# A change to a kernel

A Trainium2 kernel in raw Bass. Each change is traced through the code before it is run; then its result is given, and at the end why.

## The inputs

From the reference program:

~~~python
kernel_name = 'mk_adj_resnorm_d2_adj_r2_12ec9a'
~~~

The reference program's inputs, by name, type and shape:

~~~text
x: float32 [4096, 128]
adj: float32 [4096, 4096]
L0_gnn_gcn_w: float32 [128, 128]
L0_gnn_gcn_b: float32 [128]
L0_gnn_ln_g: float32 [128]
L0_gnn_ln_b: float32 [128]
L0_gnn_w_in: float32 [128, 512]
L0_gnn_conv_w: float32 [256, 4]
L0_gnn_conv_b: float32 [256]
L0_gnn_w_xp: float32 [256, 40]
L0_gnn_w_dt: float32 [8, 256]
L0_gnn_b_dt: float32 [256]
L0_gnn_A_log: float32 [256, 16]
L0_gnn_D_skip: float32 [256]
L0_gnn_w_out: float32 [256, 128]
L1_gnn_x2: float32 [4096, 128]
L1_gnn_eps1: float32 [1]
L1_gnn_eps2: float32 [1]
L1_gnn_W1: float32 [3, 128, 128]
L1_gnn_b1: float32 [3, 128]
L1_gnn_W2: float32 [3, 128, 128]
L1_gnn_b2: float32 [3, 128]
L1_gnn_Wm: float32 [128, 256]
L1_gnn_bm: float32 [128]
~~~

## The kernel

This version passes the check below. Parts that the changes do not touch are left out, as marked.

~~~python
import concourse.bass as bass
from concourse import mybir
from contextlib import ExitStack
F32 = mybir.dt.float32
ALU = mybir.AluOpType
ACT = mybir.ActivationFunctionType
P = 128
N = 4096
D = 128
T = 512
NC = N // T
JT = T // P
G = 2
S = 16
R = 8
KC = 4
HALO = KC - 1
L = 3
NBLK = N // T
RING = 4
SLOTS = 4
SLOTS_C = 3
AHEAD = 2
KEEP = 5
EPS = 1e-5
LOG_EXP = "natural_log_exp_and_others"
ROW_B = 16
PACK = {}
_at = 0
for _n, _w in (("gcn_w", D), ("w_in", 4 * P), ("w_xp", G * (R + 2 * S)), ("w_out", G * D),
               ("W1", L * D), ("W2", L * D), ("Wm", 2 * D),
# ... lines 32 to 34 left out
    _at += _w
PACK_W = _at
HALVES = {"one": (0, 1), "x": (0,), "x2": (1,)}
RAMP = [("x", 0, k) for k in range(NBLK)]
FILL_BLOCKS = [("x", 1, k) for k in range(NBLK)]
FILL = {"gcn": 3, "cen": 3, "var": 5, "in_x": 13, "x_proj": 3, "dt0": 5}
_ones = [("one", n, k) for n in range(2, NC) for k in range(NBLK)]
_pairs = [[("two", m, k), ("two", m + 1, k)] for m in (0, 2, 4) for k in range(NBLK)]
_late = {6: [("x2", 0, k) for k in range(NBLK)], 7: [("x2", 1, k) for k in range(NBLK)]}
X2_ROWS = (2, 3, 4, 5, 6, 7, 0, 1)
def chunk_blocks(c):
    if c < 2:
        return _ones[10 * c:10 * (c + 1)]
    if c < 5:
        ones = _ones[20 + 8 * (c - 2):20 + 8 * (c - 1)]
        p, q = _pairs[2 * (c - 2)], _pairs[2 * (c - 2) + 1]
        if c == 2:
            return ones[:7] + p + ones[7:] + q
        return ones[:1] + p + ones[1:6] + q + ones[6:]
    if c == 5:
        p = _pairs[6:12]
        return _ones[44:45] + p[0] + _ones[45:] + p[1] + p[2] + p[3] + p[4] + p[5]
    p, x2 = _pairs[12 + 6 * (c - 6):18 + 6 * (c - 6)], _late[c]
    out = []
    for q in range(4):
        out = out + x2[2 * q:2 * q + 2] + p[q]
    return out + p[4] + p[5]
AFTER_BLOCKS = [("two", 6, k) for k in range(NBLK)]
AFTER = len(AFTER_BLOCKS)
TAIL_BLOCKS = [("two", NC - 1, k) for k in range(NBLK)]
LOADS = RAMP + FILL_BLOCKS
FIRST = []
for _c in range(NC):
    FIRST.append(len(LOADS))
    LOADS = LOADS + chunk_blocks(_c)
AFTER_AT = len(LOADS)
LOADS = LOADS + AFTER_BLOCKS
TAIL_AT = len(LOADS)
LOADS = LOADS + TAIL_BLOCKS
assert len(set(LOADS)) == len(LOADS) == 2 * NC * NBLK + 2 * NBLK
TWOS = [i for i, blk in enumerate(LOADS) if blk[0] == "two"]
def opens(i):
    return LOADS[i][1] not in (1, 3, 5)
def closes(i):
    return LOADS[i][1] not in (0, 2, 4)
SUM_OF = {}
# ... lines 81 to 84 left out
BANK = {}
# ... lines 86 to 97 left out
def sum_before(no):
    return max([q for q in range(no) if BANK[q] == BANK[no]], default=-1)
def origin(c):
    return 2 if c == 0 else 4
def mlps(c):
    if c == 0:
        return []
    if c < NC - 1:
        return [(c - 1, 12)]
    return [(6, 3), (7, 13)]
def chain_steps(c):
    table = {}
    def put(unit, half, name, n):
        table.setdefault((unit, half), []).append((name, n))
    put(0, 1, "z", c)
    if c:
        put(2, 0, "out", c - 1)
    for q, at in mlps(c):
        put(at, 0, "mlp0", q)
        put(at, 1, "mlp1", q)
        put(at + 1, 0, "mlp2", q)
        put(at + 1, 1, "mlp3", q)
    if c + 1 < NC:
        o = origin(c)
        put(o - 1, 1, "gcn", c + 1)
        put(o, 1, "cen", c + 1)
        put(o + 1, 0, "var", c + 1)
        put(o + 2, 0, "in_x", c + 1)
        put(o + 4, 1, "x_proj", c + 1)
        put(o + 5, 0, "dt1", c + 1)
        put(o + 5, 1, "dt0", c + 1)
    return table
COST = {"z": 2, "out": 2, "in_x": 2, "x_proj": 2}
def spread_blocks(c):
    table = chain_steps(c)
    blocks = range(FIRST[c], FIRST[c] + len(chunk_blocks(c)))
    tiles = [(i, jt, 2 if LOADS[i][0] == "one" else 1) for i in blocks for jt in range(JT)]
    fixed = [sum(COST.get(name, 1) for name, _ in table.get((u, h), ())) for u in range(S) for h in range(2)]
    share = (sum(t[2] for t in tiles) + sum(fixed)) / (2 * S)
    done, at, units = 0.0, 0, []
    for slot in range(2 * S):
        done += fixed[slot]
        segment = []
        while at < len(tiles) and (done + tiles[at][2] / 2 <= share * (slot + 1) or slot == 2 * S - 1):
            i, jt, cost = tiles[at]
            if segment and segment[-1][0] == i:
                segment[-1] = (i, segment[-1][1], jt + 1)
            else:
                segment.append((i, jt, jt + 1))
            done += cost
            at += 1
        units.append(segment)
    return [[units[2 * u], units[2 * u + 1]] for u in range(S)]
BLOCKS = [spread_blocks(c) for c in range(NC)]
UNIT_OF = {i: (c, u) for c in range(NC) for u in range(S) for h in range(2) for i, lo, hi in BLOCKS[c][u][h] if hi == JT}
def last_block(n, half):
    return max(i for i, blk in enumerate(LOADS) if blk[0] in HALVES and blk[1:] == (n, NBLK - 1)
               and half in HALVES[blk[0]])
def sums_added(c, unit):
    return sum(1 for i in TWOS if closes(i) and i in UNIT_OF and UNIT_OF[i] < (c, unit))
def sums_here(c, unit):
    before = (c, unit - 1) if unit else (c - 1, S - 1)
    return [i for i in TWOS if closes(i) and UNIT_OF.get(i) == before]
def two_layer_graph_kernel(nc, blocks, x_d, x2_d, pack_d, w_dt_d, eps1_d, eps2_d, bm_d, rows_d, out_d):
    ctx = ExitStack()
    with ctx:
        def sb(name, shape, dt=F32):
            return ctx.enter_context(nc.sbuf_tensor(name, shape, dt))
        def pb(name, shape=(P, T)):
            return ctx.enter_context(nc.psum_tensor(name, list(shape), F32))
        def sem(name):
            return ctx.enter_context(nc.semaphore(name))
        x_s = sb("x_s", [P, N // P, D])
        x2_s = sb("x2_s", [P, N // P, D])
        ring = sb("ring", [P, RING, JT, T])
# ... lines 173 to 189 left out
        dbc = sb("dbc", [P, T])
# ... lines 191 to 193 left out
        mv = sb("mv", [P, 2, JT, 2])
        rstd = sb("rstd", [P, 2, JT])
# ... lines 196 to 198 left out
        wx3 = sb("wx3", [P, G, P])
        w_dt = sb("w_dt", [P, G * P])
        A = sb("A", [P, G, S])
        mean_w = sb("mean_w", [P, P])
        cen_w = sb("cen_w", [P, P])
        one_row = sb("one_row", [P, 1])
# ... lines 205 to 210 left out
        def w(name):
            return pack[:, PACK[name][0]:PACK[name][1]]
        gcn_w, w_in = w("gcn_w"), w("w_in")
        w_xp = w("w_xp").rearrange("p (g n) -> p g n", g=G)
# ... lines 215 to 223 left out
        p_two = pb("p_two")
        p_dA = [pb("p_dA0"), pb("p_dA1")]
        p_h = pb("p_h", (P, G, T))
        p_m = pb("p_m")
        p_m4 = p_m[:, :].rearrange("p (t n) -> p t n", t=JT)
        bm_tiles = bm[:, :].rearrange("p (t n) -> p t n", t=1).to_broadcast([P, JT, D])
        def both(row):
            return row.rearrange("p (g t) -> p g t", g=1).to_broadcast([P, G, T])
        s_pack, s_wdt, s_consts_in = sem("s_pack"), sem("s_wdt"), sem("s_consts_in")
        s_xs = [sem(f"s_xs{i}") for i in range(NBLK)]
        s_x2s = [sem(f"s_x2s{i}") for i in range(NBLK)]
        s_zero, s_A = sem("s_zero"), sem("s_A")
        s_mean_w, s_cen_w, s_wx3, s_scales = (sem(n) for n in ("s_mean_w", "s_cen_w", "s_wx3", "s_scales"))
        s_gw, s_bxzp, s_wp, s_win, s_bias = (sem(n) for n in ("s_gw", "s_bxzp", "s_wp", "s_win", "s_bias"))
        s_tile = [sem(f"s_tile{i}") for i in range(JT)]
        s_blk = [sem(f"s_blk{i}") for i in range(RING)]
# ... lines 240 to 251 left out
        s_dbcp, s_dbc = sem("s_dbcp"), sem("s_dbc")
        s_dtp, s_abs, s_sp, s_dt, s_dtu, s_yinit = (sem(n) for n in (
            "s_dtp", "s_abs", "s_sp", "s_dt", "s_dtu", "s_yinit"))
        s_yg, s_o, s_r, s_stats, s_aggr, s_rv, s_shift, s_x1 = (sem(n) for n in (
            "s_yg", "s_o", "s_r", "s_stats", "s_aggr", "s_rv", "s_shift", "s_x1"))
        s_mm2, s_mr2, s_res0, s_res1, s_two_add = (sem(n) for n in ("s_mm2", "s_mr2", "s_res0", "s_res1", "s_two_add"))
        s_l, s_f, s_mg, s_fr, s_fst, s_fv, s_fin = (sem(n) for n in (
            "s_l", "s_f", "s_mg", "s_fr", "s_fst", "s_fv", "s_fin"))
        s_out = [sem("s_out0"), sem("s_out1")]
        def wait(eng, s, value):
            if value > 0:
                eng.wait_ge(s, value)
        def filled(i):
            return s_blk[i % RING], 16 * (i // RING + (i % RING > 0))
        def sum_bank(i):
            return {"two": p_two, "x": p_x, "x2": p_x2}[BANK[SUM_OF[i]]]
        def mb4(k):
            return mb[:, k, :].rearrange("p (t n) -> p t n", t=JT)
        def last_r(k):
            return prod[:, k % 2, 0, :].rearrange("p (t n) -> p t n", t=JT)
        def fcount(k, l):
            done = 0
            for t in range(NC + 5):
                for ll in (2, 1, 0):
                    kk = t - 1 - ll
                    if 0 <= kk < NC:
                        done += 1
                        if (kk, ll) == (k, l):
                            return done
            return 0
        def layer_bank(l):
            return (p_dA[0][:, :], p_dA[1][:, :], p_h[:, 0, :])[l]
        def merge_bank(k):
            return (p_h[:, 1, :], p_m[:, :])[k % 2].rearrange("p (t n) -> p t n", t=JT)
        block = ctx.enter_context(nc.Block())
        @block.sync
        def _(sp_):
            def load(i):
                kind, m, k = LOADS[i]
                wait(sp_, s_blk_used, i - RING + 1)
                src = blocks[k, m] if kind == "two" else blocks[m, k]
                sp_.dma_start(ring[:, i % RING, :, :], src).then_inc(s_blk[i % RING], 16)
            for jt in range(JT):
                sp_.dma_start(x_s[:, jt, :], x_d[0, :, jt]).then_inc(s_tile[jt], 16)
                sp_.dma_start(ring[:, 0, jt, :], blocks[0, 0, :, jt]).then_inc(s_tile[jt], 16)
            for k in range(1, NBLK):
                sp_.dma_start(x_s[:, JT * k:JT * (k + 1), :], x_d[k]).then_inc(s_xs[k], 16)
                load(k)
                if k == 4:
                    sp_.dma_start(pack[:, :], pack_d).then_inc(s_pack, 16)
            sp_.dma_start(w_dt[0:R + 1, :], w_dt_d).then_inc(s_wdt, 16)
            sp_.dma_start(scale1[:, :], eps1_d).then_inc(s_consts_in, 16)
            sp_.dma_start(scale2[:, :], eps2_d).then_inc(s_consts_in, 16)
            sp_.dma_start(bm[:, :], bm_d).then_inc(s_consts_in, 16)
            for k in range(NBLK):
                load(NBLK + k)
                sp_.dma_start(x2_s[:, JT * k:JT * (k + 1), :], x2_d[k]).then_inc(s_x2s[k], 16)
            for i in range(2 * NBLK, len(LOADS)):
                load(i)
            for k in range(NC):
                sp_.wait_ge(s_fin, k + 1)
                sp_.dma_start(out_d[k], mb4(k % 2)).then_inc(s_out[k % 2], 16)
            for q in range(2):
                sp_.wait_ge(s_out[q], 16 * (NC // 2))
        @block.tensor
        def _(pe):
            def one(i, lo, hi):
                kind, n, k = LOADS[i]
                if lo == 0 and i:
                    pe.wait_ge(*filled(i))
                for half in HALVES[kind]:
                    bank, tiles = ((p_x, x_s), (p_x2, x2_s))[half]
                    if k == 0 and lo == 0:
                        if half == 0:
                            wait(pe, s_ax, n)
                        else:
                            wait(pe, s_ax2, X2_ROWS.index(n))
                            if n < 2:
                                pe.wait_ge(s_two_add, 2 + max(q for q in BANK if BANK[q] == "x2"
                                                              and q < SUM_OF[min(t for t in TWOS if t > i)]))
                    if half == 1 and i < FIRST[1]:
                        pe.wait_ge(s_x2s[k], 16)
                    for jt in range(lo, hi):
                        j = JT * k + jt
                        last = pe.matmul(bank[:, :], tiles[:, j, :], ring[:, i % RING, jt, :],
                                         start=j == 0, stop=j == N // P - 1)
                    if k == NBLK - 1 and hi == JT and half == 0 and kind == "one":
                        last.then_inc(s_px, 1)
                if hi == JT:
                    last.then_inc(s_blk_used, 1)
            def two(i, lo, hi):
                kind, m, k = LOADS[i]
                no = SUM_OF[i]
                if lo == 0:
                    pe.wait_ge(s_x1, m + 1)
                    if opens(i):
                        pe.wait_ge(s_two_add, 2 + sum_before(no))
                        if BANK[no] == "x":
                            pe.wait_ge(s_ax, NC)
                        elif BANK[no] == "x2":
                            pe.wait_ge(s_ax2, NC - 2 if i < FIRST[6] else NC - 1 if i < FIRST[7] else NC)
                    pe.wait_ge(*filled(i))
                for jt in range(lo, hi):
                    last = pe.matmul(sum_bank(i)[:, :], x1[:, m % KEEP, jt, :], ring[:, i % RING, jt, :],
                                     start=jt == 0 and opens(i), stop=jt == JT - 1 and closes(i))
                if hi == JT:
                    last.then_inc(s_blk_used, 1)
            def adjacency(c, unit, half):
                for i, lo, hi in BLOCKS[c][unit][half]:
                    if LOADS[i][0] in HALVES:
                        one(i, lo, hi)
                    else:
                        if lo == 0 and opens(i) and BANK[SUM_OF[i]] == "two":
                            pe.wait_ge(s_zcopy, G * (c + 1))
                            if unit > origin(c) and c + 1 < NC:
                                pe.wait_ge(s_dt, G * (c + 1) + 1)
                        two(i, lo, hi)
            def step(name, n):
# ... lines 370 to 391 left out
                elif name == "z":
                    pe.wait_ge(s_dt, G * (n + 1))
                    wait(pe, s_res0, n - 1)
                    pe.matmul(p_m[:, :], w_in[:, P * G:P * (G + 1)], hr[:, :], start=True, stop=True).then_inc(s_z, 1)
                    pe.wait_ge(s_two_add, 1 + sums_added(n, 0))
                    pe.matmul(p_two[:, :], w_in[:, P * (G + 1):P * (G + 2)], hr[:, :],
                              start=True, stop=True).then_inc(s_z, 1)
                elif name == "x_proj":
                    pe.wait_ge(s_u, G * (n + 1))
                    for g in range(G):
                        last = pe.matmul(p_m[:, :], wx3[:, g, :], u[:, g, :], start=g == 0, stop=g == G - 1)
                    last.then_inc(s_dbcp, 1)
                elif name == "dt1":
                    pe.wait_ge(s_dbc, n + 1)
                    pe.matmul(p_two[:, :], w_dt[0:R + 1, P:2 * P], dbc[0:R + 1, :],
                              start=True, stop=True).then_inc(s_dtp, 1)
                elif name == "dt0":
                    pe.wait_ge(s_dbc, n + 1)
                    pe.matmul(p_m[:, :], w_dt[0:R + 1, 0:P], dbc[0:R + 1, :],
                              start=True, stop=True).then_inc(s_dtp, 1)
                elif name == "out":
                    pe.wait_ge(s_yg, n + 1)
                    if n < NC - 1:
# ... lines 415 to 417 left out
                    for t in range(JT):
                        for g in range(G):
                            last = pe.matmul(p_m4[:, t, :], y[:, n % 2, g, P * t:P * (t + 1)], w_out[:, g, :],
                                             start=g == 0, stop=g == G - 1)
                    last.then_inc(s_o, 1)
                elif name == "mlp0":
                    pe.wait_ge(s_ax2, n + 1)
# ... lines 425 to 448 left out
            for q in range(2 * G):
                last = pe.matmul(p_h[:, 1, q:q + 1], w_in[:, P * q:P * (q + 1)], w("ln_b"), start=True, stop=True)
            last.then_inc(s_bxzp, 1)
            pe.wait_ge(s_wx3, 1)
            pe.wait_ge(s_mean_w, 1)
            pe.wait_ge(s_wdt, 16)
            tile = 0
            for name in ("gcn", "cen", "var", "in_x", "x_proj", "dt1", "dt0"):
                step(name, 0)
                if name == "gcn":
                    pe.wait_ge(s_cen_w, 1)
                    pe.wait_ge(s_gw, 1)
                    pe.matmul(p_h[:, 0, :], cen_w[:, :], u[:, 0, :], start=True, stop=True).then_inc(s_wp, 1)
                for _ in range(FILL.get(name, 0)):
                    one(NBLK + tile // JT, tile % JT, tile % JT + 1)
# ... lines 464 to 500 left out
        def _(act):
            def decay(c, unit):
                i = S * c + unit
                if unit == 0:
                    act.wait_ge(s_dt, G * (c + 1))
                for g in range(G):
                    wait(act, s_scan, G * (i - 1) + g + 1)
                    act.activation(p_dA[g][:, :], dt_[:, c % 2, g, :], ACT.Exp,
                                   scale=A[:, g, unit:unit + 1]).then_inc(s_dA, 1)
            def spread_row(i):
                c, unit = i // S, i % S
                if unit == 0:
                    act.wait_ge(s_rows, 16 * (c + 1))
                wait(act, s_bmul, i - SLOTS + 1)
                act.dma_start(spread[:, i % SLOTS, :],
                              rows_d[c % 2, unit:unit + 1, :].to_broadcast([P, T])).then_inc(s_spread[i % SLOTS], 16)
            def spread_row_C(i):
                c, unit = i // S, i % S
                if unit == 0:
                    act.wait_ge(s_rows, 16 * (c + 1))
                wait(act, s_cmul, i - SLOTS_C + 1)
                act.dma_start(spread_C[:, i % SLOTS_C, :], rows_d[c % 2, S + unit:S + unit + 1, :].to_broadcast([P, T])
                              ).then_inc(s_spread_C[i % SLOTS_C], 16)
            def take_x(n):
                if n < 2:
                    act.wait_ge(s_blk_used, last_block(n, 0) + 1)
                else:
                    act.wait_ge(s_px, n - 1)
                wait(act, s_gcn, n - 1)
                act.activation(ax[:, n % 2, :], p_x[:, :], ACT.Copy).then_inc(s_ax, 1)
            def take_x2(n):
                q = X2_ROWS.index(n)
                act.wait_ge(s_blk_used, last_block(n, 1) + 1)
                wait(act, s_mm2, 4 * (q - 2) + 1)
                act.activation(ax2[:, q % 2, :], p_x2[:, :], ACT.Copy).then_inc(s_ax2, 1)
            def step(name, n):
# ... lines 537 to 582 left out
                elif name == "x_proj":
                    act.wait_ge(s_dbcp, n + 1)
                    wait(act, s_dtp, G * n)
                    wait(act, s_rows, 16 * n)
                    wait(act, s_x1, n - 1)
                    act.activation(dbc[0:64, :], p_m[0:64, :], ACT.Identity, bias=one_row[0:64, :]).then_inc(s_dbc, 1)
                    act.wait_ge(s_dbc, n + 1)
                    act.dma_start(rows_d[b], dbc[ROW_B:ROW_B + 2 * S, :]).then_inc(s_rows, 16)
                elif name == "softplus":
                    for q, (g, bank) in enumerate(((1, p_two), (0, p_m))):
                        act.wait_ge(s_dtp, G * n + q + 1)
                        act.activation(dt_[:, b, g, :], bank[:, :], ACT.Abs).then_inc(s_abs, 1)
                    act.wait_ge(s_abs, 3 * n + 2)
                    act.activation(dt_[:, b, :, :], dt_[:, b, :, :], ACT.Exp, scale=-1.0).then_inc(s_abs, 1)
                    act.wait_ge(s_abs, 3 * n + 3)
                    act.activation(dt_[:, b, :, :], dt_[:, b, :, :], ACT.Ln, bias=1.0).then_inc(s_sp, 1)
                elif name == "y_init":
                    wait(act, s_o, n - 1)
# ... lines 601 to 626 left out
            def steps_of(c):
                table = {}
                def put(unit, name, n):
                    table.setdefault(unit, []).append((name, n))
# ... lines 631 to 633 left out
                if c == NC - 1:
                    put(2, "silu_gate", c)
                    put(2, "log_exp", c)
                for q, at in mlps(c):
                    put(at, "mlp0", q)
                    put(at, "mlp1", q)
                    put(at + 1, "mlp2", q)
                if c + 1 < NC:
                    o = origin(c)
                    put(o - 1, "gcn", c + 1)
# ... lines 644 to 673 left out
            for c in range(NC):
                table = steps_of(c)
                for unit in range(S):
# ... lines 677 to 685 left out
                    for name, n in table.get(unit, ()):
                        step(name, n)
                    for n in range(NC):
                        if n >= 2 and UNIT_OF[last_block(n, 0)] == (c, unit):
                            take_x(n)
                        if UNIT_OF[last_block(n, 1)] == (c, unit):
                            take_x2(n)
            step("x1", NC - 1)
            for t in range(NC + 5):
                for l, dst in ((2, sq[:, :]), (1, ax[:, 1, :]), (0, hr[:, :])):
                    k = t - 1 - l
                    if 0 <= k < NC:
                        act.wait_ge(s_l, fcount(k, l))
                        if l == 2:
                            wait(act, s_mg, k)
                        act.activation(dst, layer_bank(l), ACT.Relu, bias=b1[:, l:l + 1],
                                       scale=scale1[:, :] if l == 0 else 1.0).then_inc(s_f, 1)
# ... lines 703 to 710 left out
        def _(dve):
            def scans(c, unit):
                i = S * c + unit
                dve.wait_ge(s_bmul, i + 1)
                wait(dve, s_cmul, i)
                wait(dve, s_state, i)
                for g in range(G):
                    dve.wait_ge(s_dA, G * i + g + 1)
                    first = 0.0 if c == 0 else state[:, unit, g:g + 1]
                    dve.tensor_tensor_scan(p_h[:, g, :], p_dA[g][:, :], bh[:, i % 3, g, :], first,
                                           ALU.mult, ALU.add).then_inc(s_scan, 1)
            def times_C(c, unit):
                i = S * c + unit
                wait(dve, s_acc, i - 1)
                dve.wait_ge(s_spread_C[i % SLOTS_C], 16 * (i // SLOTS_C + 1))
                dve.wait_ge(s_scan, G * (i + 1))
                dve.tensor_copy(state[:, unit, :], p_h[:, :, T - 1]).then_inc(s_state, 1)
                dve.tensor_tensor(prod[:, i % 2, :, :], p_h[:, :, :], both(spread_C[:, i % SLOTS_C, :]),
                                  ALU.mult).then_inc(s_cmul, 1)
            def taps(n, g):
                bank = (p_m, p_two)[g]
                dve.wait_ge(s_xcv, G * n + g + 1)
                for k in range(KC - 1):
                    if k:
                        dve.wait_ge(s_tap, (KC - 2) * (G * n + g) + k)
                    dve.scalar_tensor_tensor(out=bank[:, :], in0=xcv[:, g, k:k + T], scalar=conv_w[:, g, k:k + 1],
                                             in1=bank[:, :], op0=ALU.mult, op1=ALU.add
                                             ).then_inc(s_tap if k < KC - 2 else s_conv, 1)
            def add_sum(i):
                k = LOADS[i][2]
                dve.wait_ge(s_blk_used, i + 1)
                dve.tensor_tensor(acc2[:, T * k:T * (k + 1)], sum_bank(i)[:, :], acc2[:, T * k:T * (k + 1)],
                                  ALU.add).then_inc(s_two_add, 1)
            def statistics(src, s_st, n):
                for t in range(JT):
                    last = dve.bn_stats(bn6[:, t, :], src[:, t, :])
                last.then_inc(s_st, 1)
                dve.wait_ge(s_st, 2 * n + 1)
            def aggregate(s_st, b):
                for t in range(JT):
                    last = dve.bn_aggr(mv[:, b, t, :], bn6[:, t, :])
                return last
            def step(name, n):
                b = n % 2
                if name == "var":
                    dve.wait_ge(s_rs, n + 1)
                    dve.tensor_tensor(hr[:, :], hr[:, :], p_m[:, :], ALU.mult).then_inc(s_h, 1)
                elif name in ("taps0", "taps1"):
                    taps(n, int(name[4]))
                elif name == "dt_sum":
                    dve.wait_ge(s_sp, n + 1)
                    for g, bank in ((1, p_two), (0, p_m)):
                        dve.scalar_tensor_tensor(out=dt_[:, b, g, :], in0=bank[:, :], scalar=0.0, in1=dt_[:, b, g, :],
                                                 op0=ALU.max, op1=ALU.add).then_inc(s_dt, 1)
                elif name == "out":
                    dve.wait_ge(s_o, n + 1)
                    wait(dve, s_dtp, G * min(n + 1, NC))
                    dve.tensor_tensor(r4, p_m4, x_s[:, JT * n:JT * (n + 1), :], ALU.add).then_inc(s_r, 1)
                    dve.wait_ge(s_r, n + 1)
                    statistics(r4, s_stats, n)
                    aggregate(s_stats, b).then_inc(s_aggr, 1)
                    dve.wait_ge(s_aggr, n + 1)
                    dve.tensor_scalar(nmean[:, :], mv[:, b, :, 0], -1.0, None, ALU.mult).then_inc(s_stats, 1)
                elif name == "mlp3":
                    rows = X2_ROWS[n]
                    tiles = resid[:, JT * rows:JT * (rows + 1), :]
                    dve.wait_ge(s_mm2, 4 * n + 4)
                    if rows < 2:
                        dve.wait_ge(s_res1, rows + 1)
                        dve.tensor_tensor(tiles, p_m4, tiles, ALU.add).then_inc(s_res0, 1)
                    else:
                        dve.tensor_tensor(tiles, p_m4, bm_tiles, ALU.add).then_inc(s_res0, 1)
            def steps_of(c):
                table = {}
                def put(unit, place, name, n):
                    table.setdefault((unit, place), []).append((name, n))
                if c:
                    put(3, 0, "out", c - 1)
                for q, at in mlps(c):
                    if at + 2 < S:
                        put(at + 2, 0, "mlp3", q)
                    else:
                        put(at + 1, 1, "mlp3", q)
                if c + 1 < NC:
                    o = origin(c)
                    put(o + 2, 0, "var", c + 1)
# ... lines 797 to 801 left out
            dve.wait_ge(s_pack, 16)
            dve.tensor_scalar(u[:, 0, :], w_in, w("ln_g"), None, ALU.mult).then_inc(s_gw, 1)
            dve.wait_ge(s_bxzp, 1)
            dve.tensor_copy(b_xz[:, :], p_h[:, 1, 0:2 * G]).then_inc(s_bias, 1)
# ... lines 806 to 843 left out
            dve.wait_ge(s_res1, NC - 1)
            tiles = resid[:, JT * (NC - 1):JT * NC, :]
            dve.tensor_tensor(tiles, tiles, x1[:, (NC - 1) % KEEP, :, :], ALU.add).then_inc(s_res1, 1)
            for t in range(NC + 6):
                if t < NC:
                    add_sum(TAIL_AT + t)
                k = t - 4
                if 0 <= k < NC:
                    wait(dve, s_fin, k - 1)
                    dve.wait_ge(s_res1, NC if k == NC - 1 else k + 1)
                    dve.wait_ge(s_mg, k + 1)
                    dve.tensor_tensor(last_r(k), merge_bank(k), resid[:, JT * k:JT * (k + 1), :],
                                      ALU.add).then_inc(s_fr, 1)
                    dve.wait_ge(s_fr, k + 1)
                    statistics(last_r(k), s_fst, k)
                    aggregate(s_fst, k % 2).then_inc(s_fst, 1)
                k = t - 5
                if 0 <= k < NC:
                    if k >= 2:
                        dve.wait_ge(s_out[k % 2], 16 * (k // 2))
                    dve.wait_ge(s_fv, 2 * k + 2)
                    for q in range(JT):
                        last = dve.tensor_scalar(mb4(k % 2)[:, q, :], last_r(k)[:, q, :], mv[:, k % 2, q, 0:1],
                                                 rstd[:, k % 2, q:q + 1], ALU.subtract, ALU.mult)
                    last.then_inc(s_fin, 1)
        @block.gpsimd
        def _(pool):
            def times_B(i):
                c, unit = i // S, i % S
                if unit == 0:
                    pool.wait_ge(s_dtu, c + 1)
                wait(pool, s_scan, G * (i - 2))
                pool.wait_ge(s_spread[i % SLOTS], 16 * (i // SLOTS + 1))
                pool.tensor_tensor(bh[:, i % 3, :, :], both(spread[:, i % SLOTS, :]), dtu[:, c % 2, :, :],
                                   ALU.mult).then_inc(s_bmul, 1)
            def add_product(i):
                c, unit = i // S, i % S
                if unit == 0:
                    pool.wait_ge(s_yinit, G * (c + 1))
                pool.wait_ge(s_cmul, i + 1)
                wait(pool, s_acc, i)
                pool.tensor_tensor(y[:, c % 2, :, :], y[:, c % 2, :, :], prod[:, i % 2, :, :],
                                   ALU.add).then_inc(s_acc, 1)
            def step(name, n):
                b = n % 2
                if name == "dtu":
                    pool.wait_ge(s_dt, G * (n + 1))
                    pool.wait_ge(s_u, G * (n + 1))
                    pool.tensor_tensor(dtu[:, b, :, :], dt_[:, b, :, :], u[:, :, :], ALU.mult).then_inc(s_dtu, 1)
                elif name == "gate_y":
                    pool.wait_ge(s_acc, S * (n + 1))
                    pool.wait_ge(s_gate, n + 1)
                    pool.tensor_tensor(y[:, b, :, :], y[:, b, :, :], gate[:, :, :], ALU.mult).then_inc(s_yg, 1)
                elif name == "resid":
                    pool.wait_ge(s_x1, n + 1)
                    tiles = resid[:, JT * n:JT * (n + 1), :]
                    if n < 2:
                        pool.wait_ge(s_consts_in, 48)
                        pool.tensor_tensor(tiles, bm_tiles, x1[:, n % KEEP, :, :], ALU.add).then_inc(s_res1, 1)
                    else:
                        pool.wait_ge(s_res0, n - 1)
                        pool.tensor_tensor(tiles, tiles, x1[:, n % KEEP, :, :], ALU.add).then_inc(s_res1, 1)
            pool.memset(xcv[:, :, 0:HALO], 0.0)
            pool.memset(one_row[:, :], 0.0)
            pool.memset(cen_w[:, :], -1.0 / D)
            pool.memset(wx3[:, :, :], 0.0).then_inc(s_zero, 1)
            pool.wait_ge(s_zero, 1)
            pool.affine_select(out=cen_w[:, :], in_=cen_w[:, :], compare_op=ALU.not_equal, fill=1.0 - 1.0 / D,
                               base=0, pattern=[[-1, P]], channel_multiplier=1).then_inc(s_cen_w, 1)
            pool.affine_select(out=one_row[:, :], in_=one_row[:, :], compare_op=ALU.not_equal, fill=1.0,
                               base=-R, pattern=[[0, 1]], channel_multiplier=1)
            pool.memset(mean_w[:, :], 1.0 / D).then_inc(s_mean_w, 1)
            pool.memset(acc2[:, :], 0.0).then_inc(s_two_add, 1)
            pool.wait_ge(s_pack, 16)
            pool.tensor_copy(wx3[:, :, 0:R], w_xp[:, :, 0:R])
            pool.tensor_copy(wx3[:, :, ROW_B:ROW_B + S], w_xp[:, :, R:R + S])
            pool.tensor_copy(wx3[:, :, ROW_B + S:ROW_B + 2 * S], w_xp[:, :, R + S:R + 2 * S]).then_inc(s_wx3, 1)
            step("dtu", 0)
            for i in range(AHEAD):
# ... lines 923 to 933 left out
                        times_B(i + AHEAD)
                    if unit == 5 and c:
                        step("resid", c - 1)
def kernel(**inputs):
    import numpy as np
    import concourse.bacc as bacc
    from concourse.bass_utils import run_bass_kernel_spmd as run
    a = {k.replace("L0_gnn_", "").replace("L1_gnn_", ""): np.asarray(v) for k, v in inputs.items()}
    def rows(m):
        m = m.reshape(m.shape[0], -1)
        return m.reshape(-1, P, m.shape[1]).transpose(1, 0, 2).reshape(P, -1)
    parts = {
        "gcn_w": a["gcn_w"], "w_in": a["w_in"], "w_xp": rows(a["w_xp"]), "w_out": rows(a["w_out"]),
        "W1": a["W1"].transpose(2, 0, 1).reshape(D, -1), "W2": a["W2"].transpose(2, 0, 1).reshape(D, -1),
        "Wm": rows(a["Wm"].T), "gcn_b": rows(a["gcn_b"]), "ln_g": rows(a["ln_g"]), "ln_b": rows(a["ln_b"]),
        "conv_w": rows(a["conv_w"]), "conv_b": rows(a["conv_b"]),
        "D_skip": rows(a["D_skip"]), "A_log": rows(a["A_log"]), "b1": a["b1"].T, "b2": a["b2"].T,
    }
    adj = a["adj"].reshape(NC, T, NBLK, JT, P).transpose(0, 2, 4, 3, 1)
    x, x2 = (a[n].reshape(NC, JT, P, D).transpose(0, 2, 1, 3) for n in ("x", "x2"))
    arrays = {
        "adj_blocks": np.ascontiguousarray(adj),
        "x_tiles": np.ascontiguousarray(x), "x2_tiles": np.ascontiguousarray(x2),
        "pack_w": np.ascontiguousarray(np.concatenate([parts[n] for n in PACK], axis=1)),
        "w_dt_rows": np.ascontiguousarray(np.concatenate([a["w_dt"], a["b_dt"].reshape(1, -1)], axis=0)),
        "eps1_in": np.ascontiguousarray(a["eps1"]), "eps2_in": np.ascontiguousarray(a["eps2"]),
        "bm_in": np.ascontiguousarray(a["bm"]),
    }
    nc = bacc.Bacc("TRN2", target_bir_lowering=False, num_devices=1)
    d = {k: nc.dram_tensor(k, v.shape, F32, kind="ExternalInput").ap() for k, v in arrays.items()}
    out = nc.dram_tensor("out_tiles", (NC, P, JT, D), F32, kind="ExternalOutput").ap()
    def spread(ap):
        return ap.rearrange("(a n) -> a n", a=1).to_broadcast([P, ap.shape[0]])
    rows_d = nc.dram_tensor("bc_rows", (2, 2 * S, T), F32, kind="Internal").ap()
    two_layer_graph_kernel(nc, d["adj_blocks"], d["x_tiles"], d["x2_tiles"], d["pack_w"], d["w_dt_rows"],
                           spread(d["eps1_in"]), spread(d["eps2_in"]), spread(d["bm_in"]), rows_d, out)
    res = run(nc, [arrays], core_ids=[0])
    got = res.results[0]["out_tiles"]
    return np.ascontiguousarray(got.transpose(0, 2, 1, 3).reshape(N, D))
~~~

## The check

Each version is built for the chip and then run in the instruction-level simulator with its race detector on. The run must end, and the outputs must be finite and agree with the reference within bounds. A version can fail by a data race, a semaphore race, a deadlock, NaN or inf, wrong values, a read of memory that it has not written, or a refusal by the build. The simulator fills memory that was never written with NaN and refuses most reads of bytes that still belong to an earlier tile.

## Change 1, to the kernel above

~~~diff
--- before.py
+++ after.py
@@ -25,6 +25,7 @@
 EPS = 1e-5
 LOG_EXP = "natural_log_exp_and_others"
 ROW_B = 16
+ROW_DT = (0, 64)
 PACK = {}
 _at = 0
 for _n, _w in (("gcn_w", D), ("w_in", 4 * P), ("w_xp", G * (R + 2 * S)), ("w_out", G * D),
@@ -35,9 +36,15 @@
     _at += _w
 PACK_W = _at
 HALVES = {"one": (0, 1), "x": (0,), "x2": (1,)}
+def block_steps(blk):
+    kind, n, k = blk
+    if kind == "two":
+        return [(0, jt) for jt in range(JT)]
+    halves = HALVES[kind][::-1] if (kind, n, k) == ("one", 2, 0) else HALVES[kind]
+    return [(half, jt) for half in halves for jt in range(JT)]
 RAMP = [("x", 0, k) for k in range(NBLK)]
 FILL_BLOCKS = [("x", 1, k) for k in range(NBLK)]
-FILL = {"gcn": 3, "cen": 3, "var": 5, "in_x": 13, "x_proj": 3, "dt0": 5}
+FILL = {"gcn": 3, "cen": 3, "var": 5, "in_x": 13, "x_proj": 3, "dt": 5}
 _ones = [("one", n, k) for n in range(2, NC) for k in range(NBLK)]
 _pairs = [[("two", m, k), ("two", m + 1, k)] for m in (0, 2, 4) for k in range(NBLK)]
 _late = {6: [("x2", 0, k) for k in range(NBLK)], 7: [("x2", 1, k) for k in range(NBLK)]}
@@ -98,13 +105,13 @@
 def sum_before(no):
     return max([q for q in range(no) if BANK[q] == BANK[no]], default=-1)
 def origin(c):
-    return 2 if c == 0 else 4
+    return 3 if c == 0 else 4
 def mlps(c):
     if c == 0:
         return []
     if c < NC - 1:
-        return [(c - 1, 12)]
-    return [(6, 3), (7, 13)]
+        return [(c - 1, (24, 25, 26, 27))]
+    return [(6, (6, 8, 10, 12)), (7, (26, 27, 28, 29))]
 def chain_steps(c):
     table = {}
     def put(unit, half, name, n):
@@ -112,11 +119,9 @@
     put(0, 1, "z", c)
     if c:
         put(2, 0, "out", c - 1)
-    for q, at in mlps(c):
-        put(at, 0, "mlp0", q)
-        put(at, 1, "mlp1", q)
-        put(at + 1, 0, "mlp2", q)
-        put(at + 1, 1, "mlp3", q)
+    for q, halves in mlps(c):
+        for l, at in enumerate(halves):
+            put(at // 2, at % 2, f"mlp{l}", q)
     if c + 1 < NC:
         o = origin(c)
         put(o - 1, 1, "gcn", c + 1)
@@ -124,35 +129,40 @@
         put(o + 1, 0, "var", c + 1)
         put(o + 2, 0, "in_x", c + 1)
         put(o + 4, 1, "x_proj", c + 1)
-        put(o + 5, 0, "dt1", c + 1)
-        put(o + 5, 1, "dt0", c + 1)
+        put(o + 5, 0, "dt", c + 1)
     return table
 COST = {"z": 2, "out": 2, "in_x": 2, "x_proj": 2}
 def spread_blocks(c):
     table = chain_steps(c)
     blocks = range(FIRST[c], FIRST[c] + len(chunk_blocks(c)))
-    tiles = [(i, jt, 2 if LOADS[i][0] == "one" else 1) for i in blocks for jt in range(JT)]
+    parts = [(i, q) for i in blocks for q in range(len(block_steps(LOADS[i])))]
     fixed = [sum(COST.get(name, 1) for name, _ in table.get((u, h), ())) for u in range(S) for h in range(2)]
-    share = (sum(t[2] for t in tiles) + sum(fixed)) / (2 * S)
+    share = (len(parts) + sum(fixed)) / (2 * S)
     done, at, units = 0.0, 0, []
     for slot in range(2 * S):
         done += fixed[slot]
         segment = []
-        while at < len(tiles) and (done + tiles[at][2] / 2 <= share * (slot + 1) or slot == 2 * S - 1):
-            i, jt, cost = tiles[at]
+        while at < len(parts) and (done + 0.5 <= share * (slot + 1) or slot == 2 * S - 1):
+            i, q = parts[at]
             if segment and segment[-1][0] == i:
-                segment[-1] = (i, segment[-1][1], jt + 1)
+                segment[-1] = (i, segment[-1][1], q + 1)
             else:
-                segment.append((i, jt, jt + 1))
-            done += cost
+                segment.append((i, q, q + 1))
+            done += 1
             at += 1
         units.append(segment)
     return [[units[2 * u], units[2 * u + 1]] for u in range(S)]
 BLOCKS = [spread_blocks(c) for c in range(NC)]
-UNIT_OF = {i: (c, u) for c in range(NC) for u in range(S) for h in range(2) for i, lo, hi in BLOCKS[c][u][h] if hi == JT}
+def unit_of(i, q):
+    return next(((c, u) for c in range(NC) for u in range(S) for h in range(2)
+                 for b, lo, hi in BLOCKS[c][u][h] if b == i and lo <= q < hi), None)
+UNIT_OF = {i: unit_of(i, len(block_steps(LOADS[i])) - 1) for i in range(FIRST[0], FIRST[-1] + len(chunk_blocks(NC - 1)))}
 def last_block(n, half):
     return max(i for i, blk in enumerate(LOADS) if blk[0] in HALVES and blk[1:] == (n, NBLK - 1)
                and half in HALVES[blk[0]])
+def rows_complete(n, half):
+    i = last_block(n, half)
+    return unit_of(i, block_steps(LOADS[i]).index((half, JT - 1)))
 def sums_added(c, unit):
     return sum(1 for i in TWOS if closes(i) and i in UNIT_OF and UNIT_OF[i] < (c, unit))
 def sums_here(c, unit):
@@ -233,7 +243,8 @@
         s_xs = [sem(f"s_xs{i}") for i in range(NBLK)]
         s_x2s = [sem(f"s_x2s{i}") for i in range(NBLK)]
         s_zero, s_A = sem("s_zero"), sem("s_A")
-        s_mean_w, s_cen_w, s_wx3, s_scales = (sem(n) for n in ("s_mean_w", "s_cen_w", "s_wx3", "s_scales"))
+        s_mean_w, s_cen_w, s_wx3, s_scales, s_one_row = (sem(n) for n in (
+            "s_mean_w", "s_cen_w", "s_wx3", "s_scales", "s_one_row"))
         s_gw, s_bxzp, s_wp, s_win, s_bias = (sem(n) for n in ("s_gw", "s_bxzp", "s_wp", "s_win", "s_bias"))
         s_tile = [sem(f"s_tile{i}") for i in range(JT)]
         s_blk = [sem(f"s_blk{i}") for i in range(RING)]
@@ -279,6 +290,14 @@
                         if (kk, ll) == (k, l):
                             return done
             return 0
+        def normalise(eng, k):
+            if k >= 2:
+                eng.wait_ge(s_out[k % 2], 16 * (k // 2))
+            eng.wait_ge(s_fv, 2 * k + 2)
+            for q in range(JT):
+                last = eng.tensor_scalar(mb4(k % 2)[:, q, :], last_r(k)[:, q, :], mv[:, k % 2, q, 0:1],
+                                         rstd[:, k % 2, q:q + 1], ALU.subtract, ALU.mult)
+            last.then_inc(s_fin, 1)
         def layer_bank(l):
             return (p_dA[0][:, :], p_dA[1][:, :], p_h[:, 0, :])[l]
         def merge_bank(k):
@@ -299,7 +318,8 @@
                 load(k)
                 if k == 4:
                     sp_.dma_start(pack[:, :], pack_d).then_inc(s_pack, 16)
-            sp_.dma_start(w_dt[0:R + 1, :], w_dt_d).then_inc(s_wdt, 16)
+            for row in ROW_DT:
+                sp_.dma_start(w_dt[row:row + R + 1, :], w_dt_d).then_inc(s_wdt, 16)
             sp_.dma_start(scale1[:, :], eps1_d).then_inc(s_consts_in, 16)
             sp_.dma_start(scale2[:, :], eps2_d).then_inc(s_consts_in, 16)
             sp_.dma_start(bm[:, :], bm_d).then_inc(s_consts_in, 16)
@@ -319,9 +339,9 @@
                 kind, n, k = LOADS[i]
                 if lo == 0 and i:
                     pe.wait_ge(*filled(i))
-                for half in HALVES[kind]:
+                for half, jt in block_steps(LOADS[i])[lo:hi]:
                     bank, tiles = ((p_x, x_s), (p_x2, x2_s))[half]
-                    if k == 0 and lo == 0:
+                    if k == 0 and jt == 0:
                         if half == 0:
                             wait(pe, s_ax, n)
                         else:
@@ -329,15 +349,14 @@
                             if n < 2:
                                 pe.wait_ge(s_two_add, 2 + max(q for q in BANK if BANK[q] == "x2"
                                                               and q < SUM_OF[min(t for t in TWOS if t > i)]))
-                    if half == 1 and i < FIRST[1]:
+                    if half == 1 and jt == 0 and i < FIRST[1]:
                         pe.wait_ge(s_x2s[k], 16)
-                    for jt in range(lo, hi):
-                        j = JT * k + jt
-                        last = pe.matmul(bank[:, :], tiles[:, j, :], ring[:, i % RING, jt, :],
-                                         start=j == 0, stop=j == N // P - 1)
-                    if k == NBLK - 1 and hi == JT and half == 0 and kind == "one":
+                    j = JT * k + jt
+                    last = pe.matmul(bank[:, :], tiles[:, j, :], ring[:, i % RING, jt, :],
+                                     start=j == 0, stop=j == N // P - 1)
+                    if kind == "one" and half == 0 and j == N // P - 1:
                         last.then_inc(s_px, 1)
-                if hi == JT:
+                if hi == len(block_steps(LOADS[i])):
                     last.then_inc(s_blk_used, 1)
             def two(i, lo, hi):
                 kind, m, k = LOADS[i]
@@ -401,14 +420,12 @@
                     for g in range(G):
                         last = pe.matmul(p_m[:, :], wx3[:, g, :], u[:, g, :], start=g == 0, stop=g == G - 1)
                     last.then_inc(s_dbcp, 1)
-                elif name == "dt1":
+                elif name == "dt":
                     pe.wait_ge(s_dbc, n + 1)
-                    pe.matmul(p_two[:, :], w_dt[0:R + 1, P:2 * P], dbc[0:R + 1, :],
-                              start=True, stop=True).then_inc(s_dtp, 1)
-                elif name == "dt0":
-                    pe.wait_ge(s_dbc, n + 1)
-                    pe.matmul(p_m[:, :], w_dt[0:R + 1, 0:P], dbc[0:R + 1, :],
-                              start=True, stop=True).then_inc(s_dtp, 1)
+                    for g, bank in ((1, p_two), (0, p_m)):
+                        rows = slice(ROW_DT[g], ROW_DT[g] + R + 1)
+                        pe.matmul(bank[:, :], w_dt[rows, P * g:P * (g + 1)], dbc[rows, :],
+                                  start=True, stop=True).then_inc(s_dtp, 1)
                 elif name == "out":
                     pe.wait_ge(s_yg, n + 1)
                     if n < NC - 1:
@@ -451,9 +468,9 @@
             last.then_inc(s_bxzp, 1)
             pe.wait_ge(s_wx3, 1)
             pe.wait_ge(s_mean_w, 1)
-            pe.wait_ge(s_wdt, 16)
+            pe.wait_ge(s_wdt, 32)
             tile = 0
-            for name in ("gcn", "cen", "var", "in_x", "x_proj", "dt1", "dt0"):
+            for name in ("gcn", "cen", "var", "in_x", "x_proj", "dt"):
                 step(name, 0)
                 if name == "gcn":
                     pe.wait_ge(s_cen_w, 1)
@@ -585,7 +602,7 @@
                     wait(act, s_dtp, G * n)
                     wait(act, s_rows, 16 * n)
                     wait(act, s_x1, n - 1)
-                    act.activation(dbc[0:64, :], p_m[0:64, :], ACT.Identity, bias=one_row[0:64, :]).then_inc(s_dbc, 1)
+                    act.activation(dbc[:, :], p_m[:, :], ACT.Identity, bias=one_row[:, :]).then_inc(s_dbc, 1)
                     act.wait_ge(s_dbc, n + 1)
                     act.dma_start(rows_d[b], dbc[ROW_B:ROW_B + 2 * S, :]).then_inc(s_rows, 16)
                 elif name == "softplus":
@@ -634,10 +651,9 @@
                 if c == NC - 1:
                     put(2, "silu_gate", c)
                     put(2, "log_exp", c)
-                for q, at in mlps(c):
-                    put(at, "mlp0", q)
-                    put(at, "mlp1", q)
-                    put(at + 1, "mlp2", q)
+                for q, halves in mlps(c):
+                    for l, at in enumerate(halves[:L]):
+                        put(at // 2, f"mlp{l}", q)
                 if c + 1 < NC:
                     o = origin(c)
                     put(o - 1, "gcn", c + 1)
@@ -686,9 +702,9 @@
                     for name, n in table.get(unit, ()):
                         step(name, n)
                     for n in range(NC):
-                        if n >= 2 and UNIT_OF[last_block(n, 0)] == (c, unit):
+                        if n >= 2 and rows_complete(n, 0) == (c, unit):
                             take_x(n)
-                        if UNIT_OF[last_block(n, 1)] == (c, unit):
+                        if rows_complete(n, 1) == (c, unit):
                             take_x2(n)
             step("x1", NC - 1)
             for t in range(NC + 5):
@@ -786,11 +802,9 @@
                     table.setdefault((unit, place), []).append((name, n))
                 if c:
                     put(3, 0, "out", c - 1)
-                for q, at in mlps(c):
-                    if at + 2 < S:
-                        put(at + 2, 0, "mlp3", q)
-                    else:
-                        put(at + 1, 1, "mlp3", q)
+                for q, halves in mlps(c):
+                    unit = halves[L] // 2
+                    put(min(unit + 1, S - 1), int(unit == S - 1), "mlp3", q)
                 if c + 1 < NC:
                     o = origin(c)
                     put(o + 2, 0, "var", c + 1)
@@ -844,7 +858,7 @@
             dve.wait_ge(s_res1, NC - 1)
             tiles = resid[:, JT * (NC - 1):JT * NC, :]
             dve.tensor_tensor(tiles, tiles, x1[:, (NC - 1) % KEEP, :, :], ALU.add).then_inc(s_res1, 1)
-            for t in range(NC + 6):
+            for t in range(NC + 4):
                 if t < NC:
                     add_sum(TAIL_AT + t)
                 k = t - 4
@@ -857,15 +871,7 @@
                     dve.wait_ge(s_fr, k + 1)
                     statistics(last_r(k), s_fst, k)
                     aggregate(s_fst, k % 2).then_inc(s_fst, 1)
-                k = t - 5
-                if 0 <= k < NC:
-                    if k >= 2:
-                        dve.wait_ge(s_out[k % 2], 16 * (k // 2))
-                    dve.wait_ge(s_fv, 2 * k + 2)
-                    for q in range(JT):
-                        last = dve.tensor_scalar(mb4(k % 2)[:, q, :], last_r(k)[:, q, :], mv[:, k % 2, q, 0:1],
-                                                 rstd[:, k % 2, q:q + 1], ALU.subtract, ALU.mult)
-                    last.then_inc(s_fin, 1)
+            normalise(dve, NC - 1)
         @block.gpsimd
         def _(pool):
             def times_B(i):
@@ -910,12 +916,15 @@
             pool.wait_ge(s_zero, 1)
             pool.affine_select(out=cen_w[:, :], in_=cen_w[:, :], compare_op=ALU.not_equal, fill=1.0 - 1.0 / D,
                                base=0, pattern=[[-1, P]], channel_multiplier=1).then_inc(s_cen_w, 1)
-            pool.affine_select(out=one_row[:, :], in_=one_row[:, :], compare_op=ALU.not_equal, fill=1.0,
-                               base=-R, pattern=[[0, 1]], channel_multiplier=1)
+            for q, row in enumerate(ROW_DT):
+                wait(pool, s_one_row, q)
+                pool.affine_select(out=one_row[:, :], in_=one_row[:, :], compare_op=ALU.not_equal, fill=1.0,
+                                   base=-(row + R), pattern=[[0, 1]], channel_multiplier=1).then_inc(s_one_row, 1)
             pool.memset(mean_w[:, :], 1.0 / D).then_inc(s_mean_w, 1)
             pool.memset(acc2[:, :], 0.0).then_inc(s_two_add, 1)
             pool.wait_ge(s_pack, 16)
-            pool.tensor_copy(wx3[:, :, 0:R], w_xp[:, :, 0:R])
+            for row in ROW_DT:
+                pool.tensor_copy(wx3[:, :, row:row + R], w_xp[:, :, 0:R])
             pool.tensor_copy(wx3[:, :, ROW_B:ROW_B + S], w_xp[:, :, R:R + S])
             pool.tensor_copy(wx3[:, :, ROW_B + S:ROW_B + 2 * S], w_xp[:, :, R + S:R + 2 * S]).then_inc(s_wx3, 1)
             step("dtu", 0)
@@ -934,6 +943,8 @@
                         times_B(i + AHEAD)
                     if unit == 5 and c:
                         step("resid", c - 1)
+            for k in range(NC - 1):
+                normalise(pool, k)
 def kernel(**inputs):
     import numpy as np
     import concourse.bacc as bacc
~~~

### Trace

1. Hunks in order.
- `ROW_DT = (0, 64)`: second copy of the dt rows in `w_dt`, `wx3`, `one_row`, `dbc`.
- `block_steps`: an ordered list of (half, jt) per block, reversed for ("one", 2, 0). `FILL` has "dt" for "dt0".
- `origin(0)` 2 to 3; `mlps` gives half-slots; `chain_steps` merges dt1/dt0.
- `spread_blocks`, `unit_of`, `UNIT_OF`, `rows_complete`: placement by single matmul.
- New `s_one_row`; `normalise(eng, k)` on `mb`, `prod`, `mv`, `rstd`, `s_fin`.
- `w_dt` loaded twice on `s_wdt`, wait 32.
- `one` walks parts; `s_px`, `s_blk_used` moved.
- `dt` matmuls into `p_two` and `p_m`; the `dbc` activation covers 128 rows.
- ACT and DVE tables follow; `take_x`/`take_x2` use `rows_complete`.
- DVE tail runs to NC + 4, then `normalise(dve, NC - 1)`; Pool gets `normalise(pool, k)` for k = 0..6.
- Pool fills `one_row` twice and copies `w_xp` into `wx3` twice.

2. Does the copy at 64 hold right values? `wx3` columns 64..71 receive `w_xp[:, :, 0:R]`; columns 16..47 hold B and C, so nothing overlaps. `base=-(row + R)` puts ones at partitions 8 and 72. `dbc` rows 64..72 thus equal rows 0..8, and `w_dt[64:73]` receives the same 9 DRAM rows. The second select waits for `s_one_row` 1 before rereading `one_row`, and both precede the `s_wx3` increment that PE awaits.

3. Are the dt matmuls legal? Operands start at partitions 64 and 0, both permitted row-tile positions, and the outputs go to different banks, `p_two` and `p_m`. The Trainium skill's PSUM page makes only different row tiles in the same bank a hazard. Order g=1, then g=0 matches `softplus`, which expects `p_two` at G*n+1 and `p_m` at G*n+2. The widened `dbc` write keeps waits `s_dtp` and `s_rows`. `s_wdt` reaches 32 only when both loads land.

4. Does `one` still count correctly? An "x" block has 4 parts, a "one" block 8. The fill calls use `tile % JT`, and FILL sums to 3+3+5+13+3+5 = 32 = 8 blocks of 4. Block 16, reversed, runs half 1 first: row 2 has `X2_ROWS.index(2)` = 0, so no wait; it takes `s_x2s[0]` at jt 0. Half 0 then waits `s_ax` 2. `s_px` rides on half 0's j = 31, while the block's last part is half 1, so no matmul carries both increments. A "two" block still ends at 4.

5. Can the new placement deadlock at a "two" opening? The danger is an opening in the `two` bank between unit 5 and the dt step at unit 9, because it waits for `s_dt` from a later PE step. Chunk 6 had 80 parts plus 17 fixed, share 3.031; now 16, share 3.0. The second pair starts after 24 parts: slot 9 needs 24+6+0.5 = 30.5, above both 30.3 and 30.0, so slot 10 (unit 5) in both versions. Chunk 5's second pair starts after 40: slot 16 needs 40+9+0.5 = 49.5, under 51.5 and 51.0, the same slot. Chunk 3's opens after 8 parts near slot 3, and the next after 56, past unit 9. The `BANK` assignment is left out; these openings do not move into the dangerous range.

6. Do the mlp moves keep order? (24, 25, 26, 27) is units 12, 12, 13, 13 as before, and mlp3 on DVE stays at 14. In chunk 7, q = 6 becomes units 3, 4, 5, 6 with DVE at 7; q = 7 gives 13, 13, 14, 14 with DVE at 15. `s_res0` still rises in q order. Step bodies are partly left out; nothing printed breaks.

7. Is `take_x` or `take_x2` earlier than its data? `take_x` waits `s_px` n-1, raised by the last half-0 matmul; `take_x2` still waits for the whole block. Both close on these waits.

8. Is `normalise` legal on Pool? `mb`, `prod`, `mv` and `rstd` are SBUF, so the ban on PSUM does not apply. Each Pool trip waits `s_fv` 2k+2 and, from k = 2, `s_out[k % 2]` 16*(k//2). DVE's overwrite of `prod` slot k%2 and `mv[k%2]` waits `s_fin` k-1; for k = 2 that is 1, Pool's k = 0 done. For k = 7 it is 6, Pool's k = 0..5 done.

9. Who can raise `s_fin` to each value? Formerly one engine raised it in k order. Now Pool raises seven times and DVE once. The sync queue uses `sp_.wait_ge(s_fin, k + 1)`: k = 0..5 need 1..6. Can DVE raise among those? Its single increment follows `wait(dve, s_fin, 6)` in iteration k = 7, so 1..6 are Pool's alone.

10. Value 7, for `out_d[6]`: must Pool's k = 6 precede DVE's k = 7? DVE's last call waits `s_out[1]` >= 48 (outputs 1, 3, 5) and `s_fv` >= 16. Output 5 is issued after `s_fin` 6, hence after Pool's k = 5 only. Aggregate 7 waited `s_fin` 6, `s_res1`, `s_mg` 8 and `s_fr`; none names Pool's k = 6. Pool's k = 6 waits `s_out[0]` >= 48 and `s_fv` 14. Thus after `s_fin` = 6 either Pool's k = 6 or DVE's k = 7 may bring it to 7. ACT's final lines are partly left out; no printed line ties k = 7's statistics to Pool's k = 6.

11. Consequence: `sp_.wait_ge(s_fin, 7)` can be met by DVE's increment while Pool still writes `mb` slot 0, and the DMA of `out_d[6]` then reads it. Order within Pool's queue says nothing about DVE's. In the likely timing Pool is first, since output 5's DMA must complete before DVE goes, so the data may well come out right; the ambiguity of the wait remains regardless of timing.

12. Does the other shared counter have this flaw? `s_two_add` is raised by Pool once and DVE later, but the first sum opens on `2 + sum_before` = 1, so Pool's precedes. That one is ordered; `s_fin` is not.

13. Weighing: dt duplication, part-wise placement and fills trace cleanly. The fault is `s_fin` with two unordered incrementers at the wait for 7. The forecast is a semaphore race first; the unordered read of `mb` slot 0 is its data-side consequence.

Verdict before the run: it fails with a semaphore race (chance of passing: 8 in 100).

### Result

The version failed with a semaphore race.

~~~text
SemaphoreRace: SP (I-377) waits for semaphore $203 s_fin >= 7, which can be met by Pool (I-6646) (incremented it to 7) and also by DVE (I-5739) (incremented it to 8): on hardware the wait may pass after either.
~~~

## Trying a fix

Step 10 found it: SP's wait for `s_fin` >= 7 expects Pool's k = 6, which took the counter to 7, but DVE's increment, recorded at 8, is unordered with it. DVE must first wait for Pool's seventh increment, as it already does for `s_res1`.

~~~diff
--- before.py
+++ after.py
@@ -872,4 +872,5 @@
                     statistics(last_r(k), s_fst, k)
                     aggregate(s_fst, k % 2).then_inc(s_fst, 1)
+            dve.wait_ge(s_fin, NC - 1)
             normalise(dve, NC - 1)
         @block.gpsimd
~~~

Only Pool can supply the first seven increments, and DVE's eighth now follows them, so SP's wait for 7 has one meaning. Pool's k = 6 needs `s_fv` 14 and output 4, neither of which rests on DVE's final `normalise`, so no cycle appears. The remaining risk is a fault the first one hid, such as an `mb` or `rstd` hazard resting on left-out lines; it weighs moderately. Chance of passing: 84 in 100.

The patched version passed the check.

The pass bears out the forecast in the simulator; nothing was run on a chip. The added wait cures the fault but orders more than needed: all four of DVE's final `tensor_scalar` calls now follow Pool's k = 6, and that overlap is given up, although only the call that carries the increment needed holding. That `s_fv` 14 does not rest on DVE's final `normalise` leaned on left-out ACT lines.

## Why change 1 failed

The rule: an increment that a wait does not count, but that could otherwise supply the waited value first, is safe only when it is ordered after that wait or after the increments the wait does count. The message shows its breach. In the kernel before change 1 DVE alone raised `s_fin`, in k order. By the code, a chip on which DVE finished first would let SP start `out_d[6]` while Pool still writes `mb` slot 0, so stale rows could be stored.

The trace in hindsight. The forecast was right; steps 9 and 10 decided it.

Step 5 gives the dangerous range correctly. The wait needs `unit > origin(c)` and PE takes dt at unit `origin(c) + 5`, which means units 5 to 8, and unit 9 up to the dt step, for chunks 2 to 6; chunk 0, where `origin` changed, and chunk 1 have only "one" blocks and so no such opening. Its counts of 80 parts, 17 fixed and 16 after the change recompute.

Step 12 is incomplete where it speaks of "the other shared counter": Pool's `resid` and DVE both raise `s_res1` as well. That one is ordered by `dve.wait_ge(s_res1, NC - 1)`, the pattern that the repair follows.

Steps 5, 6 and 10 touched left-out lines (`BANK`, step bodies, ACT's tail) and said so. The patched version's pass settles the placement doubt for the simulator.

To carry over. When part of a loop's work moves to a second engine that raises the same counting semaphore, check for every waited value whether an increment that the wait does not count could supply it first. If one could, order it after the wait or after the increments that the wait counts. An index at which the work passes from one engine to the other is a good place to start.
